# A change to a kernel

A Trainium2 kernel in raw Bass. Each change is traced through the code before it is run; then its result is given, and at the end why.

## The inputs

From the reference program:

~~~python
kernel_name = 'mk_macaron_d1_jaxref_r8_9c23ff'
~~~

The reference program's inputs, by name, type and shape:

~~~text
L0_attn_x: float32 [4, 512, 256]
L0_attn_Wqkv: float32 [256, 768]
L0_attn_bqkv: float32 [768]
L0_attn_Wo: float32 [256, 256]
L0_attn_bo: float32 [256]
L0_ffn_norm_w: float32 [256]
L0_ffn_gate_w: float32 [16, 256]
L0_ffn_gate_b: float32 [16]
L0_ffn_w1: float32 [16, 512, 256]
L0_ffn_b1: float32 [16, 512]
L0_ffn_w2: float32 [16, 256, 256]
L0_ffn_b2: float32 [16, 256]
~~~

## The kernel

This version passes the check below. Parts that the changes do not touch are left out, as marked.

~~~python
import math
import concourse.bass as bass
from concourse import mybir
from contextlib import ExitStack
f32 = mybir.dt.float32
f16 = mybir.dt.float16
bf16 = mybir.dt.bfloat16
u32 = mybir.dt.uint32
i32 = mybir.dt.int32
ALU = mybir.AluOpType
ACT = mybir.ActivationFunctionType
AX = mybir.AxisListType
P = 128
B, SEQ, H = 4, 512, 256
T = B * SEQ
NT = T // P
TPB = SEQ // P
HC = H // P
# ... lines 19 to 21 left out
ROW = H + E
GELU_LIMIT = 7.0 / (1.0 + math.exp(-1.702 * 7.0))
HEADS, D = 16, 16
HG = P // 32
QG = HEADS // HG
# ... lines 27 to 29 left out
WS = 2.0 ** 6
S = TS * WS
MASKED = -1e30
def build(nc, x, wqkv, bias_qk, bv, wo, bo, query_rows, key_rows, norm_w, gate_w, gate_b, w1, b1, w2, b2, out):
    ctx = ExitStack()
# ... lines 35 to 44 left out
    def keep(name, shape, dt=f32):
        return ctx.enter_context(nc.sbuf_tensor(name, shape, dt))
    def spread(vector, n=P):
        return vector.rearrange("(a n) -> a n", a=1).broadcast_to([n, vector.shape[0]])
    def chained(eng, s, start=0):
        count = [start]
        def step(instruction):
            count[0] += 1
            instruction.then_inc(s, 1)
            eng.wait_ge(s, count[0])
        return step
    def hold(eng):
        eng.sem_inc(holds, 1)
    def rounds(eng, count, emit):
        emit(0)
        with eng.Fori(1, count) as i:
            emit(i)
    def later(n, first):
        return not isinstance(n, int) or n >= first
    def rsqrt(dve, step, out_, var, shifted, root, newton, to_root, rooted, value):
        dve.tensor_scalar(shifted, var, EPS, None, ALU.add).then_inc(to_root, 1)
# ... lines 66 to 71 left out
    with ctx:
        x_rows = [nc.dram_tensor(f"x_rows{m}", ((E + 1) * REGION, ROW), u32, kind="Internal").ap() for m in range(2)]
        y_rows = [nc.dram_tensor(f"y_rows{m}", (K * T, H), f32, kind="Internal").ap() for m in range(2)]
        X = keep("X", [P, NT, H])
# ... lines 76 to 79 left out
        ones16 = keep("ones16", [P, P], f16)
        ident = keep("ident", [P, P])
        ident16 = keep("ident16", [P, P], f16)
        before = keep("before", [P, P], f16)
        normw = keep("normw", [P, H])
        gatew = keep("gatew", [P, HC, E])
        gateb = keep("gateb", [P, E])
        iota_e = keep("iota_e", [P, E])
        region = keep("region", [P, E])
        kth = keep("kth", [P, K])
# ... lines 90 to 96 stand in the diff
                def tmp(name, shape, dt=f32):
                    return own.enter_context(nc.sbuf_tensor(f"{name}_m{m}", shape, dt))
                ev = lambda name: sem(f"{name}_{m}")
                NU, NR, NX, NY, NS = 4, 8, 8, 4, 6
# ... lines 101 to 105 left out
                mv = tmp("mv", [P, NT, 2])
# ... lines 107 to 116 left out
                row = tmp("row", [P, NR, ROW], u32)
# ... lines 118 to 141 left out
                rows = tmp("rows", [P, NX, 2 * H], f16)
# ... lines 143 to 166 left out
                with nc.Block() as block:
                    @block.sync
                    def _(sp):
# ... lines 170 to 174 left out
                        def load_rows(n):
# ... lines 176 to 179 left out
                            if n >= NX:
                                sp.wait_ge(ev("turned"), n - NX + 1)
# ... lines 182 to 184 left out
                            sp.dma_start(rows[:, c, :], x_rows[m].bitcast(f16)[bass.ds(row0, P), 0:2 * H]).then_inc(loaded[c], 16)
                            cells = x_rows[m].rearrange("r c -> (r c)")
                            sp.dma_start(goal[:, c, :], cells[bass.ds(cell, P * ROW)]
                                         .rearrange("(p c) -> p c", p=P)[:, 0:1],
                                         allow_slow_non_contiguous=True).then_inc(loaded[c], 16)
# ... lines 190 to 194 left out
                        if m == 0:
                            for n in range(B):
# ... lines 197 to 199 left out
                                if n == 0:
                                    for dst, src in ((normw[:, :], spread(norm_w)), (gateb[:, :], spread(gate_b)),
                                                     (gatew[:, :, :], gate_w)):
                                        sp.dma_start(dst, src).then_inc(ev("inputs_loaded"), 16)
                            sp.wait_ge(ev("bias_zeroed"), 1)
                            for at in (0, 32):
                                sp.dma_start(bias_raw[at:at + E, 0:2 * INNER], b1).then_inc(ev("b_loaded"), 16)
# ... lines 207 to 465 left out
                    def _(dve):
# ... lines 467 to 557 left out
                        def weigh(g):
                            some = slice(g * TPB, (g + 1) * TPB)
                            dve.wait_ge(ev("exps"), g + 1)
                            step(dve.tensor_reduce(total[:, some], ex[:, some, :], AX.X, ALU.add))
                            step(dve.tensor_scalar(total[:, some], total[:, some], 2.0 * S * WS, None, ALU.mult))
                            step(dve.reciprocal(total[:, some], total[:, some]))
                            step(dve.tensor_tensor(gate[:, some, :], ex[:, some, :],
                                                   total[:, some].unsqueeze(2).broadcast_to([P, TPB, K]), ALU.mult))
                        def slots():
# ... lines 567 to 584 left out
                            dve.tensor_tensor(slot[:, 1:2], slot[:, 1:2], slot[:, 2:3], ALU.add).then_inc(ev("slot"), 1)
# ... lines 586 to 594 left out
                        def h_out(n):
# ... lines 596 to 599 left out
                            dve.scalar_tensor_tensor(h[:, n % 2, :], p[:, n % 2, :], GELU_LIMIT, b[:, n % 2, :],
                                                     ALU.min, ALU.mult).then_inc(ev("h"), 1)
# ... lines 602 to 616 left out
                        def combine(n):
                            dve.wait_ge(y_back[n], 64)
                            for k in range(K):
                                for t in range(TPB):
# ... lines 621 to 625 left out
                                    add = dve.scalar_tensor_tensor(X[:, i, :], back[:, n % 2, k, t, :], gate[:, i, k:k + 1],
                                                                   X[:, i, :], ALU.mult, ALU.add)
                                    add.then_inc(ev("summed"), 1)
# ... lines 629 to 678 left out
                                residual((s - 24) // 2)
                        for n in range(B):
                            combine(n)
        def attention():
# ... lines 683 to 702 stand in the diff
                    w_raw = w_flat[:, :].rearrange("p (k n) -> p k n", k=HC)
                    w16 = part("w16", [P, 2, HC, 3 * H], f16)
                    bqk = part("bqk", [P, 4])
                    bvs = part("bvs", [P, H])
                    stats = part("stats_a", [P, NT, 6])
                    mv = part("mv_a", [P, NT, 2])
                    rz, shifted, root, newton = (part(f"{n}_a", [P, NT]) for n in ("rz", "shifted", "root", "newton"))
                    z = part("z_a", [P, TPB, H])
                    zT = part("zT", [P, 2, HC, SEQ], f16)
                    value = w_flat[:, 0:2 * SEQ].rearrange("p (a n) -> p a n", a=2)
                    hi = w_flat[:, 2 * SEQ:].bitcast(f16).rearrange("p (a n) -> p a n", a=2)
                    lo = part("qk_lo", [P, 2, SEQ], f16)
                    stored = [s("qk_stored0"), s("qk_stored1")]
                    block = mine.enter_context(nc.Block())
                    X4 = X[:, :, :].rearrange("p (b t) h -> p b t h", t=TPB)
                    @block.sync
                    def _(sp):
# ... lines 720 to 764 stand in the diff
                            dve.bn_stats(stats[:, i, :], X[:, i, :]).then_inc(s("stats"), 1)
                        for i in range(NT):
                            dve.wait_ge(s("stats"), i + 1)
                            dve.bn_aggr(mv[:, i, :], stats[:, i, :]).then_inc(s("moments"), 1)
                        dve.wait_ge(s("moments"), NT)
# ... lines 770 to 787 stand in the diff
                                dve.tensor_tensor(zT[:, 1, k, :], bank[k][:, :], zT[:, 0, k, :], ALU.subtract)\
# ... lines 789 to 829 stand in the diff
                                        pe.wait_ge(s("z"), b * TPB + t + 1)
# ... lines 831 to 840 stand in the diff
                                for k in range(HC):
                                    for r, w in PRODUCTS:
                                        mm = pe.matmul(bank[2 + n % 2][:, :], w16[:, w, k, n * P:(n + 1) * P],
                                                       zT[:, r, k, :], start=(k == 0 and r == 0 and w == 0),
# ... lines 845 to 972 stand in the diff
                            pe.wait_ge(s("oT"), b * QG + QG)
                            if pair:
# ... lines 975 to 1093 stand in the diff
        end_phase()
        moe(1)
        end_phase()
def kernel(L0_attn_x, L0_attn_Wqkv, L0_attn_bqkv, L0_attn_Wo, L0_attn_bo, L0_ffn_norm_w, L0_ffn_gate_w,
           L0_ffn_gate_b, L0_ffn_w1, L0_ffn_b1, L0_ffn_w2, L0_ffn_b2):
    import numpy as np
# ... lines 1100 to 1107 left out
    def parts(a):
        found = []
        for _ in range(3):
            found.append(a.astype(np.float16))
            a = a - found[-1]
        return found
    slopes = np.float32(2.0 ** (-np.arange(HEADS) / 2)).astype(np.float64)[:, None]
    place, start = np.arange(SEQ) % P, np.arange(SEQ) // P * P
    key_rows = parts(4 * slopes * (place - P // 2))
    query_rows = [np.ones((HEADS, SEQ), np.float16)] * 3
# ... lines 1118 to 1123 stand in the diff
    w1 = w1.reshape(E, H, INNER, 2).transpose(0, 1, 3, 2)
    w1 = w1.reshape(E, HC, P, 2 * INNER).transpose(0, 2, 1, 3)
    w2 = np.asarray(L0_ffn_w2).transpose(0, 2, 1).reshape(E, 2, P, H).transpose(0, 2, 1, 3)
    arrays = {
        "x": np.asarray(L0_attn_x).reshape(T, H),
        "wqkv": chunks(np.asarray(L0_attn_Wqkv)),
        "bias_qk": bqkv[0:2 * H].reshape(4, P).T,
        "bv": bqkv[2 * H:],
        "wo": chunks(heads_at_32(np.asarray(L0_attn_Wo))),
# ... lines 1133 to 1145 left out
    for name, a in arrays.items():
        a = np.ascontiguousarray(a)
        feeds[f"in_{name}"] = a
        args.append(nc.dram_tensor(f"in_{name}", a.shape, mybir.dt.from_np(a.dtype), kind="ExternalInput").ap())
# ... lines 1150 to 1153 left out
~~~

## The check

Each version is built for the chip and then run in the instruction-level simulator with its race detector on. The run must end, and the outputs must be finite and agree with the reference within bounds. A version can fail by a data race, a semaphore race, a deadlock, NaN or inf, wrong values, a read of memory that it has not written, or a refusal by the build. The simulator fills memory that was never written with NaN and refuses most reads of bytes that still belong to an earlier tile.

## Change 1, to the kernel above

~~~diff
--- before.py
+++ after.py
@@ -90,7 +90,8 @@
         tok = keep("tok", [P, NT])
         place = keep("place", [P, 1])
         pad = keep("pad", [P, ROW], u32)
-        bank = [ctx.enter_context(nc.psum_tensor(f"bank{i}", [P, 512], f32)) for i in range(8)]
+        banks = ctx.enter_context(nc.psum_tensor("banks", [P, 8, 512], f32))
+        bank = [banks[:, i, :] for i in range(8)]
         bank16 = [b[:, :].bitcast(f16) for b in bank]
         def moe(m):
             with ExitStack() as own:
@@ -683,20 +684,21 @@
             with ExitStack() as own:
                 def tmp(name, shape, dt=f32, where=own):
                     return where.enter_context(nc.sbuf_tensor(name, shape, dt))
-                qk_dram = nc.dram_tensor("qk_split", (B, 2, 2, HEADS, D, SEQ), f16, kind="Internal").ap()
-                stacks = [tmp(f"{n}_stack", [P, HEADS, SEQ], f16) for n in ("q", "k")]
+                R, HALF = 3 * D, P // 2
+                qk_dram = nc.dram_tensor("qk_split", (B, 2, R, HEADS, SEQ), f16, kind="Internal").ap()
+                stacks = [tmp(f"{n}_stack", [P, HEADS // 2, SEQ], f16) for n in ("q", "k")]
                 DV = D + 1
                 v = tmp("v", [P, NT, HEADS, DV])
                 bos = tmp("bos", [P, H])
                 s = lambda name: sem(f"att_{name}")
                 stack_loaded = [s(f"stack_loaded{g}") for g in range(QG)]
-                PARTS = ((0, 0, 1), (0, 1, 0))
+                PLACES = (((0, 1), (2,)), ((0, 2), (1,)))
                 def load_stacks(sp, b, g):
                     for c in range(2):
-                        for r in range(3):
-                            src = qk_dram[bass.ds(b, 1), c, PARTS[c][r], g * HG:(g + 1) * HG]
-                            sp.dma_start(stacks[c][r * D:(r + 1) * D, g * HG:(g + 1) * HG, :],
-                                         src.rearrange("o h d n -> d (o h) n")).then_inc(stack_loaded[g], 16)
+                        for half in range(2):
+                            src = qk_dram[b, c, :, g * HG + half:(g + 1) * HG:2, :]
+                            sp.dma_start(stacks[c][half * HALF:half * HALF + R, 2 * g:2 * g + 2, :], src)\
+                              .then_inc(stack_loaded[g], 16)
                 with ExitStack() as mine:
                     part = lambda name, shape, dt=f32: tmp(name, shape, dt, mine)
                     w_flat = part("w_raw", [P, HC * 3 * H])
@@ -720,45 +722,41 @@
                         sp.dma_start(w_raw, wqkv).then_inc(s("w_loaded"), 16)
                         for dst, src in ((bqk[:, :], bias_qk), (bvs[:, :], spread(bv)), (bos[:, :], spread(bo))):
                             sp.dma_start(dst, src).then_inc(s("loaded"), 16)
-                        sp.wait_ge(s("stacks_zeroed"), 2)
-                        R = key_rows.shape[0]
                         for stack, src in zip(stacks, (query_rows, key_rows)):
-                            sp.dma_start(stack[3 * D:3 * D + R, :, :], src).then_inc(s("loaded"), 16)
-                        def emit(b):
+                            for half in range(2):
+                                sp.dma_start(stack[half * HALF + R:(half + 1) * HALF, :, :], src[:, half::2, :])\
+                                  .then_inc(s("loaded"), 16)
+                        for b in range(B):
                             for n in range(4):
                                 c, g = n // 2, n % 2
-                                for part_, tile, ready in ((0, hi, s("qk_hi")), (1, lo, s("qk_lo"))):
+                                for places, tile, ready in zip(PLACES[c], (hi, lo), (s("qk_hi"), s("qk_lo"))):
                                     sp.wait_ge(ready, b * 4 + n + 1)
-                                    sp.dma_start(qk_dram[bass.ds(b, 1), c, part_, g * 8:(g + 1) * 8]
-                                                 .rearrange("o h d n -> (o h d) n"), tile[:, n % 2, :])\
-                                      .then_inc(stored[n % 2], 16)
-                            if isinstance(b, int):
+                                    for r in places:
+                                        dst = qk_dram[b, c, r * D:(r + 1) * D, g * 8:(g + 1) * 8, :]
+                                        sp.dma_start(dst.rearrange("d h n -> h d n"), tile[:, n % 2, :])\
+                                          .then_inc(stored[n % 2], 16)
+                            if b == 0:
                                 for j in range(2):
-                                    sp.wait_ge(stored[j], 64)
+                                    sp.wait_ge(stored[j], 96)
                                 for g in range(QG):
                                     load_stacks(sp, 0, g)
-                        rounds(sp, B, emit)
                         for j in range(2):
-                            sp.wait_ge(stored[j], B * 64)
-                        sp.wait_ge(s("loaded"), 16 * 5)
+                            sp.wait_ge(stored[j], B * 96)
+                        sp.wait_ge(s("loaded"), 16 * 7)
                     @block.gpsimd
                     def _(pool):
-                        for stack in stacks:
-                            pool.memset(stack[:, :, :], 0.0).then_inc(s("stacks_zeroed"), 1)
-                        pool.wait_ge(s("loaded"), 16 * 5)
-                        def emit(b):
+                        pool.wait_ge(s("loaded"), 16 * 7)
+                        for b in range(B):
                             for n in range(4):
-                                if later(b * 4 + n, 2) if isinstance(b, int) else True:
-                                    pool.wait_ge(stored[n % 2], b * 64 + n // 2 * 32)
+                                if b * 4 + n >= 2:
+                                    pool.wait_ge(stored[n % 2], b * 96 + n // 2 * 48)
                                 pool.wait_ge(s("qk_hi"), b * 4 + n + 1)
-                                hold(pool)
                                 pool.tensor_tensor(lo[:, n % 2, :], value[:, n % 2, :], hi[:, n % 2, :], ALU.subtract)\
                                     .then_inc(s("qk_lo"), 1)
                             pool.wait_ge(s("z"), b * TPB + TPB)
                             for t in range(TPB):
-                                Xt = X4[:, bass.ds(b, 1), t]
-                                pool.tensor_tensor(Xt, Xt, bos[:, :].rearrange("p (o h) -> p o h", o=1), ALU.add)
-                        rounds(pool, B, emit)
+                                Xt = X[:, b * TPB + t, :]
+                                pool.tensor_tensor(Xt, Xt, bos[:, :], ALU.add)
                     @block.vector
                     def _(dve):
                         for i in range(NT):
@@ -770,18 +768,17 @@
                         rsqrt(dve, chained(dve, s("rz_steps")), rz[:, :], mv[:, :, 1], shifted[:, :], root[:, :],
                               newton[:, :], s("to_root"), s("rooted"), 1)
                         dve.memset(v[:, :, :, D:], 1.0).then_inc(s("ones"), 1)
-                        for o in (4, 5):
-                            dve.memset(bank[o][:, :], 1.0).then_inc(s("banks_filled"), 1)
+                        dve.memset(bank[6][:, :], 1.0).then_inc(s("banks_filled"), 1)
                         dve.wait_ge(s("w_hi"), 1)
                         dve.scalar_tensor_tensor(w16[:, 1], w_raw, WS, w16[:, 0], ALU.mult, ALU.subtract)\
                            .then_inc(s("w_lo"), 1)
-                        dve.wait_ge(s("loaded"), 16 * 5)
-                        def emit(b):
-                            if later(b, 1):
+                        dve.wait_ge(s("loaded"), 16 * 7)
+                        for b in range(B):
+                            if b:
                                 dve.wait_ge(s("z_turned"), b * HC)
                             for t in range(TPB):
-                                one = bass.ds(b * TPB + t, 1)
-                                dve.tensor_scalar(z[:, t:t + 1, :], X[:, one, :], mv[:, one, 0], rz[:, one],
+                                i = b * TPB + t
+                                dve.tensor_scalar(z[:, t, :], X[:, i, :], mv[:, i, 0:1], rz[:, i:i + 1],
                                                   ALU.subtract, ALU.mult).then_inc(s("z"), 1)
                             for k in range(HC):
                                 dve.wait_ge(s("zT_hi"), b * HC + k + 1)
@@ -789,41 +786,38 @@
                                    .then_inc(s("zT_lo"), 1)
                             for n in range(4):
                                 dve.wait_ge(s("qk_product"), b * 4 + n + 1)
-                                if later(b, 1) or n >= 2:
+                                if b * 4 + n >= 2:
                                     dve.wait_ge(s("qk_lo"), b * 4 + n - 1)
-                                    hold(dve)
                                 dve.tensor_scalar(value[:, n % 2, :], bank[2 + n % 2][:, :], 1.0 / WS, bqk[:, n:n + 1],
                                                   ALU.mult, ALU.add).then_inc(s("value"), 1)
                             for t in range(TPB):
                                 dve.wait_ge(s("v_product"), b * TPB + t + 1)
                                 dve.scalar_tensor_tensor(
-                                    v[:, bass.ds(b * TPB + t, 1), :, 0:D],
-                                    bank[6 + t % 2][:, 0:H].rearrange("p (o h d) -> p o h d", o=1, d=D), 1.0 / WS,
-                                    bvs[:, :].rearrange("p (o h d) -> p o h d", o=1, d=D), ALU.mult, ALU.add)\
+                                    v[:, b * TPB + t, :, 0:D],
+                                    bank[4 + t % 2][:, 0:H].rearrange("p (h d) -> p h d", d=D), 1.0 / WS,
+                                    bvs[:, :].rearrange("p (h d) -> p h d", d=D), ALU.mult, ALU.add)\
                                    .then_inc(s("v"), 1)
-                        rounds(dve, B, emit)
                     @block.scalar
                     def _(act):
                         act.wait_ge(s("to_root"), 1)
                         act.activation(root[:, :], shifted[:, :], ACT.Sqrt).then_inc(s("rooted"), 1)
                         act.wait_ge(s("w_loaded"), 16)
                         act.activation(w16[:, 0], w_raw, ACT.Copy, scale=WS).then_inc(s("w_hi"), 1)
-                        def emit(b):
+                        for b in range(B):
                             for k in range(HC):
                                 act.wait_ge(s("z_turned"), b * HC + k + 1)
                                 act.activation(zT[:, 0, k, :], bank[k][:, :], ACT.Copy).then_inc(s("zT_hi"), 1)
                             for n in range(4):
-                                if later(b, 1) or n >= 2:
-                                    act.wait_ge(stored[n % 2], b * 64 + n // 2 * 32)
+                                if b * 4 + n >= 2:
+                                    act.wait_ge(stored[n % 2], b * 96 + n // 2 * 48)
                                 act.wait_ge(s("value"), b * 4 + n + 1)
                                 act.activation(hi[:, n % 2, :], value[:, n % 2, :], ACT.Copy).then_inc(s("qk_hi"), 1)
-                        rounds(act, B, emit)
                     @block.tensor
                     def _(pe):
                         PRODUCTS = ((0, 0), (0, 1), (1, 0))
-                        def emit(b):
+                        for b in range(B):
                             for k in range(HC):
-                                if k == 0 and later(b, 1):
+                                if k == 0 and b:
                                     pe.wait_ge(s("zT_lo"), b * HC)
                                 for t in range(TPB):
                                     if k == 0:
@@ -831,10 +825,10 @@
                                     mm = pe.transpose(bank[k][:, t * P:(t + 1) * P], z[:, t, k * P:(k + 1) * P],
                                                       ident[:, :])
                                 mm.then_inc(s("z_turned"), 1)
-                            if isinstance(b, int):
+                            if b == 0:
                                 pe.wait_ge(s("w_lo"), 1)
                             for n in range(4):
-                                if later(b, 1) or n >= 2:
+                                if b * 4 + n >= 2:
                                     pe.wait_ge(s("value"), b * 4 + n - 1)
                                 if n == 0:
                                     pe.wait_ge(s("zT_lo"), b * HC + HC)
@@ -845,128 +839,147 @@
                                                        stop=(k == HC - 1 and r == 1))
                                 mm.then_inc(s("qk_product"), 1)
                             for t in range(TPB):
-                                if later(b, 1) or t >= 2:
+                                if b * TPB + t >= 2:
                                     pe.wait_ge(s("v"), b * TPB + t - 1)
                                 for k in range(HC):
                                     for r, w in PRODUCTS:
-                                        mm = pe.matmul(bank[6 + t % 2][:, 0:H], zT[:, r, k, t * P:(t + 1) * P],
+                                        mm = pe.matmul(bank[4 + t % 2][:, 0:H], zT[:, r, k, t * P:(t + 1) * P],
                                                        w16[:, w, k, 2 * H:], start=(k == 0 and r == 0 and w == 0),
                                                        stop=(k == HC - 1 and r == 1))
                                 mm.then_inc(s("v_product"), 1)
-                        rounds(pe, B, emit)
-                probs = tmp("probs", [P, 2, HG, SEQ])
+                NU, U, KS, NO = B * QG, HG * TPB, 2 * TPB, 5
+                MAX_SCALE = 64.0
+                probs = [tmp(f"probs{j}", [P, HG, SEQ - j * P]) for j in range(TPB)]
                 mx = tmp("mx", [P, 2, TPB, HG])
                 wos = tmp("wos", [P, QG, H])
-                maskq = tmp("maskq", [P, P], bf16)
-                maskk = tmp("maskk", [P, P], bf16)
-                identb = tmp("identb", [P, P], bf16)
-                minus = tmp("minus", [P, HG, P], bf16)
+                maskq = tmp("maskq", [P, SEQ])
+                junk = tmp("junk", [P, 3, SEQ], bf16)
+                row_of = [tmp(f"row_of{i}", [P, P], bf16) for i in range(3)]
+                later_than = [tmp(f"later_than{i}", [P, P], bf16) for i in range(3)]
                 spread_sum = tmp("spread_sum", [P, P])
-                maxT = tmp("maxT", [P, 2, SEQ], bf16)
+                maxT = tmp("maxT", [HG, 2, SEQ], f16)
                 v_near = tmp("v_near", [P, 2, TPB, HG, DV])
-                oT = tmp("oT", [P, QG, SEQ])
-                re = tmp("re", [P, SEQ])
-                U = HG * TPB
-                by_query = lambda k: (k // TPB, k % TPB)
-                by_key = lambda k: (k // HG, k % HG)
-                ahead = {k: [u for u in range(U) if u * 12 // U == k] for k in range(U)}
-                def batches(eng, emit):
-                    emit(0)
-                    with eng.Fori(1, B - 1) as b:
-                        emit(b)
-                    emit(B - 1)
-                def follows(b, g):
-                    return not isinstance(b, int) or b * QG + g + 1 < B * QG
+                oT = tmp("oT", [P, NO, SEQ])
+                sums = tmp("sums", [P, 2, D])
+                inverse = tmp("inverse", [P, 2, D])
+                max_placed = [s("max_placed0"), s("max_placed1")]
+                sums_out = [s("sums_out0"), s("sums_out1")]
+                inverse_back = [s("inverse_back0"), s("inverse_back1")]
+                by_query = lambda u: (u // TPB, u % TPB)
+                by_key = lambda k: (k // 2, k % 2)
+                sum_rows = lambda n: oT[D::32, n % NO, :]
                 with nc.Block() as block:
                     @block.gpsimd
                     def _(pool):
                         made = s("tables")
-                        for tile in (maskq, maskk, identb, minus, spread_sum, maxT):
-                            pool.memset(tile[:], 0.0).then_inc(made, 1)
-                        pool.wait_ge(made, 6)
-                        pool.affine_select(maskq[:, :], maskq[:, :], [[-1, P]], ALU.is_ge, MASKED, 0, 1).then_inc(made, 1)
-                        pool.affine_select(maskk[:, :], maskk[:, :], [[1, P]], ALU.is_ge, MASKED, 0, -1).then_inc(made, 1)
-                        pool.affine_select(identb[:, :], identb[:, :], [[-1, P]], ALU.not_equal, 1.0, 0, 1)\
+                        for tile in (maskq, spread_sum, *row_of, *later_than):
+                            pool.memset(tile[:, :], 0.0).then_inc(made, 1)
+                        pool.wait_ge(made, 8)
+                        pool.affine_select(maskq[:, SEQ - P:], maskq[:, SEQ - P:], [[-1, P]], ALU.is_ge, MASKED, 0, 1)\
                             .then_inc(made, 1)
-                        pool.affine_select(minus[:, :, :], minus[:, :, :], [[-1, HG], [0, P]], ALU.not_equal, -1.0, 0, 1)\
-                            .then_inc(made, 1)
+                        for i, at in enumerate((0, HALF, -HALF)):
+                            pool.affine_select(row_of[i][:, :], row_of[i][:, :], [[1, P]], ALU.not_equal, 1.0, -at, -1)\
+                                .then_inc(made, 1)
+                            pool.affine_select(later_than[i][:, :], later_than[i][:, :], [[1, P]], ALU.is_ge, MASKED, -at, -1)\
+                                .then_inc(made, 1)
                         pool.affine_select(spread_sum[:, :].rearrange("p (c r) -> p c r", r=32),
                                            spread_sum[:, :].rearrange("p (c r) -> p c r", r=32),
                                            [[-32, HG], [0, 32]], ALU.not_equal, 1.0, -D, 1).then_inc(made, 1)
-                        def emit(b):
-                            for g in range(QG):
-                                n = b * QG + g
-                                if later(n, 2):
-                                    pool.wait_ge(s("weighed"), (n - 1) * TPB)
-                                pool.tensor_copy(v_near[:, g % 2].rearrange("p (o t) h d -> p o t h d", o=1),
-                                                 v[:, :, g * HG:(g + 1) * HG, :]
-                                                 .rearrange("p (b t) h d -> p b t h d", t=TPB)[:, bass.ds(b, 1)])\
-                                    .then_inc(s("v_near"), 1)
-                        rounds(pool, B, emit)
+                        for n in range(NU):
+                            b, g = n // QG, n % QG
+                            if n >= 2:
+                                pool.wait_ge(s("weighed"), (n - 1) * TPB)
+                            pool.tensor_copy(v_near[:, n % 2], v[:, b * TPB:(b + 1) * TPB, g * HG:(g + 1) * HG, :])\
+                                .then_inc(s("v_near"), 1)
                     @block.sync
                     def _(sp):
+                        def place_max(n):
+                            sp.wait_ge(s("maxT"), n + 1)
+                            if n >= QG:
+                                sp.wait_ge(s("scores_k"), (n - QG) * KS + KS)
+                            g = n % QG
+                            for half in range(2):
+                                row = half * HALF + HALF - 1
+                                sp.dma_start(stacks[0][row:row + 1, 2 * g:2 * g + 2, :], maxT[half::2, n % 2, :])\
+                                  .then_inc(max_placed[n % 2], 16)
                         sp.dma_start(wos[:, :, :], wo).then_inc(s("wo_loaded"), 16)
-                        with sp.Fori(1, B) as b:
-                            for g in range(QG):
-                                sp.wait_ge(s("scores_k"), ((b - 1) * QG + g + 1) * U)
-                                hold(sp)
-                                load_stacks(sp, b, g)
-                        for g in range(QG):
-                            sp.wait_ge(stack_loaded[g], B * 96)
+                        place_max(0)
+                        for n in range(NU + 1):
+                            if n + 1 < NU:
+                                place_max(n + 1)
+                            if n >= 1:
+                                k = n - 1
+                                sp.wait_ge(s("o_copied"), k + 1)
+                                if k >= 2:
+                                    sp.wait_ge(s("inverse"), k - 1)
+                                sp.dma_start(sums[:, k % 2, :], sum_rows(k)).then_inc(sums_out[k % 2], 16)
+                                sp.wait_ge(s("inverse"), k + 1)
+                                sp.dma_start(sum_rows(k), inverse[:, k % 2, :]).then_inc(inverse_back[k % 2], 16)
+                            if n + QG < NU:
+                                sp.wait_ge(s("scores_k"), (n + 1) * KS)
+                                load_stacks(sp, (n + QG) // QG, n % QG)
                     @block.tensor
                     def _(pe):
-                        def score_q(b, g, u):
-                            n = b * QG + g
+                        def score_q(n, u):
+                            g = n % QG
                             c, i = by_query(u)
-                            h = g * HG + c
                             if u == 0:
-                                pe.wait_ge(stack_loaded[g], b * 96 + 96)
-                            if later(n, 1) or u >= 2:
+                                pe.wait_ge(stack_loaded[g], n // QG * 64 + 64)
+                            if n * U + u >= 2:
                                 pe.wait_ge(s("max"), n * U + u - 1)
-                            o = bank[u % 2]
-                            pe.matmul(o[:, 0:(i + 1) * P], stacks[0][:, h, i * P:(i + 1) * P],
-                                      stacks[1][:, h, 0:(i + 1) * P], start=True, stop=False, skip_group_check=True)
-                            pe.matmul(o[:, i * P:(i + 1) * P], identb[:, :], maskq[:, :], start=False, stop=True,
-                                      skip_group_check=True).then_inc(s("scores_q"), 1)
-                        def turn_max(n, g):
+                            at, pair = c % 2 * HALF, 2 * g + c // 2
+                            pe.matmul(bank[u % 2][:, 0:(i + 1) * P], stacks[0][at:at + HALF - 1, pair, i * P:(i + 1) * P],
+                                      stacks[1][at:at + HALF - 1, pair, 0:(i + 1) * P], start=True, stop=True)\
+                              .then_inc(s("scores_q"), 1)
+                        def turn_max(n):
                             pe.wait_ge(s("max"), n * U + U)
+                            if n >= 4:
+                                pe.wait_ge(s("oT"), n - 3)
+                            if n >= 7:
+                                pe.wait_ge(s("x"), (n - 3) // QG * 2)
                             for i in range(TPB):
-                                mm = pe.transpose(bank[6][0:HG, i * P:(i + 1) * P], mx[:, g % 2, i, :], ident[:, :])
+                                mm = pe.transpose(bank[7][0:HG, i * P:(i + 1) * P], mx[:, n % 2, i, :], ident[:, :])
                             mm.then_inc(s("max_turned"), 1)
-                        def score_k(n, g, u):
-                            j, c = by_key(u)
-                            h, W = g * HG + c, SEQ - j * P
-                            if u == 0:
-                                pe.wait_ge(s("maxT"), n + 1)
-                            if later(n, 1) or u >= 2:
-                                pe.wait_ge(s("exp"), n * U + u - 1)
-                            o = bank[2 + u % 2]
-                            pe.matmul(o[:, 0:W], stacks[1][:, h, j * P:(j + 1) * P], stacks[0][:, h, j * P:],
-                                      start=True, stop=False, skip_group_check=True)
-                            pe.matmul(o[:, 0:W], minus[:, c, :], maxT[:, g % 2, j * P:], start=False, stop=False,
-                                      skip_group_check=True)
-                            pe.matmul(o[:, 0:P], identb[:, :], maskk[:, :], start=False, stop=True,
-                                      skip_group_check=True).then_inc(s("scores_k"), 1)
-                        def weigh(b, n, g, j):
+                        def score_k(n, k):
+                            g = n % QG
+                            j, pl = by_key(k)
+                            W, pair = SEQ - j * P, 2 * g + pl
+                            if k == 0:
+                                pe.wait_ge(max_placed[n % 2], n // 2 * 32 + 32)
+                            if n * KS + k >= 2:
+                                pe.wait_ge(s("exp"), n * KS + k - 1)
+                            o = [bank[2 + k % 2 * 2 + half] for half in range(2)]
+                            rows = [slice(half * HALF, half * HALF + HALF) for half in range(2)]
+                            for half in range(2):
+                                pe.matmul(o[half][:, 0:W], stacks[1][rows[half], pair, j * P:(j + 1) * P],
+                                          stacks[0][rows[half], pair, j * P:], start=True, stop=False,
+                                          skip_group_check=True)
+                            for half in range(2):
+                                pe.matmul(o[half][:, 0:HALF], row_of[2 * half][rows[half], :],
+                                          later_than[2 * half][rows[half], 0:HALF], start=False, stop=False,
+                                          skip_group_check=True)
+                            for half in range(2):
+                                mm = pe.matmul(o[half][:, 0:P], row_of[1 - half][rows[half], :],
+                                               later_than[1 - half][rows[half], :], start=False, stop=True,
+                                               skip_group_check=True)
+                            mm.then_inc(s("scores_k"), 1)
+                        def weigh(n, j):
                             if j == 0:
                                 pe.wait_ge(s("v_near"), n + 1)
-                            pe.wait_ge(s("exp"), n * U + (j + 1) * HG)
-                            if j == 0 and later(n, 2):
-                                pe.wait_ge(s("o_copied"), n - 1)
+                                if n:
+                                    pe.wait_ge(s("o_copied"), n)
+                            pe.wait_ge(s("exp"), n * KS + 2 * j + 2)
                             for c in range(HG):
-                                mm = pe.matmul(bank[4 + g % 2][32 * c:32 * c + DV, j * P:],
-                                               v_near[:, g % 2, j, c, :],
-                                               probs[:, j % 2, c, 0:SEQ - j * P], start=(j == 0), stop=(j == TPB - 1),
+                                mm = pe.matmul(bank[6][32 * c:32 * c + DV, j * P:], v_near[:, n % 2, j, c, :],
+                                               probs[j][:, c, :], start=(j == 0), stop=(j == TPB - 1),
                                                tile_position=(0, 32 * c), skip_group_check=True)
                             mm.then_inc(s("weighed"), 1)
-                        def spread_sums(b, g):
-                            n = b * QG + g
-                            pe.wait_ge(s("o_copied"), n + 1)
-                            if later(n, 1):
-                                pe.wait_ge(s("re"), n * 4)
-                            if g == 0 and later(b, 1):
-                                pe.wait_ge(s("x"), b * 2)
-                            pe.matmul(bank[7][:, :], spread_sum[:, :], oT[:, g, :], start=True, stop=True)\
+                        def spread_sums(n, turned):
+                            pe.wait_ge(inverse_back[n % 2], n // 2 * 16 + 16)
+                            pe.wait_ge(s("maxT"), turned)
+                            if n:
+                                pe.wait_ge(s("oT"), n)
+                            pe.matmul(bank[7][:, :], spread_sum[:, :], oT[:, n % NO, :], start=True, stop=True)\
                               .then_inc(s("sums_spread"), 1)
                         def project_out(b, pair):
                             pe.wait_ge(s("wo_loaded"), 16)
@@ -975,119 +988,108 @@
                                 pe.wait_ge(s("x"), b * 2 + 1)
                             for t in (2 * pair, 2 * pair + 1):
                                 for g in range(QG):
-                                    mm = pe.matmul(bank[7][:, t % 2 * H:(t % 2 + 1) * H], oT[:, g, t * P:(t + 1) * P],
+                                    mm = pe.matmul(bank[7][:, t % 2 * H:(t % 2 + 1) * H],
+                                                   oT[:, (b * QG + g) % NO, t * P:(t + 1) * P],
                                                    wos[:, g, :], start=(g == 0), stop=(g == QG - 1),
                                                    skip_group_check=True)
                             mm.then_inc(s("out_product"), 1)
-                        def emit(b):
-                            for g in range(QG):
-                                n = b * QG + g
-                                if g == 0 and isinstance(b, int) and b == 0:
-                                    pe.wait_ge(s("tables"), 11)
-                                    for u in range(U):
-                                        score_q(b, 0, u)
-                                    turn_max(n, g)
-                                for k in range(U):
-                                    score_k(n, g, k)
-                                    if follows(b, g):
-                                        for u in ahead[k]:
-                                            score_q(b + (g + 1) // QG, (g + 1) % QG, u)
-                                        if k == 14:
-                                            turn_max(n + 1, (g + 1) % QG)
-                                    if k in (5, 9, 13):
-                                        weigh(b, n, g, (k - 5) // 4)
-                                    if later(n, 1):
-                                        bp = b if g else b - 1
-                                        if k == 1:
-                                            weigh(bp, n - 1, (g - 1) % QG, TPB - 1)
-                                        if k == 4:
-                                            spread_sums(bp, (g - 1) % QG)
-                                        if k in (11, 14) and g == 0:
-                                            project_out(bp, (k - 11) // 3)
-                            if isinstance(b, int) and b == B - 1:
-                                weigh(b, n, g, TPB - 1)
-                                spread_sums(b, g)
-                                for pair in range(2):
-                                    project_out(b, pair)
-                        batches(pe, emit)
+                        pe.wait_ge(s("tables"), 16)
+                        for u in range(U):
+                            score_q(0, u)
+                        turn_max(0)
+                        for u in range(U):
+                            score_q(1, u)
+                        for n in range(NU + 2):
+                            for k in range(KS):
+                                if n < NU:
+                                    score_k(n, k)
+                                if n + 2 < NU:
+                                    score_q(n + 2, 2 * k)
+                                    score_q(n + 2, 2 * k + 1)
+                                if k == 1 and n + 1 < NU:
+                                    turn_max(n + 1)
+                                if k == 1 and 1 <= n <= NU:
+                                    weigh(n - 1, 2)
+                                    weigh(n - 1, 3)
+                                if k == 3 and 2 <= n:
+                                    spread_sums(n - 2, min(n + 2, NU))
+                                if k == 5 and n < NU:
+                                    weigh(n, 0)
+                                if k == 7 and n < NU:
+                                    weigh(n, 1)
+                                if k in (4, 6) and n >= QG + 1 and n % QG == 1:
+                                    project_out(n // QG - 1, (k - 4) // 2)
                     @block.scalar
                     def _(act):
-                        def rows_of_max(n, g):
+                        def rows_of_max(n):
                             act.wait_ge(s("max_turned"), n + 1)
-                            act.activation(maxT[0:HG, g % 2, :], bank[6][0:HG, :], ACT.Copy).then_inc(s("maxT"), 1)
-                        def copy_o(b, g):
-                            act.wait_ge(s("weighed"), (b * QG + g) * TPB + TPB)
-                            if g == 0 and later(b, 1):
-                                act.wait_ge(s("out_product"), b * 2)
-                            act.activation(oT[:, g, :], bank[4 + g % 2][:, :], ACT.Copy).then_inc(s("o_copied"), 1)
-                        def emit(b):
-                            for g in range(QG):
-                                n = b * QG + g
-                                if g == 0 and isinstance(b, int) and b == 0:
-                                    act.wait_ge(s("tables"), 11)
-                                    rows_of_max(n, g)
-                                for k in range(U):
-                                    j, c = by_key(k)
-                                    act.wait_ge(s("scores_k"), n * U + k + 1)
-                                    if c == 0 and (later(n, 1) or j >= 2):
-                                        act.wait_ge(s("weighed"), n * TPB + j - 1)
-                                    act.activation(probs[:, j % 2, c, 0:SEQ - j * P], bank[2 + k % 2][:, 0:SEQ - j * P],
-                                                   ACT.Exp, scale=0.25).then_inc(s("exp"), 1)
-                                    if k == 14 and follows(b, g):
-                                        rows_of_max(n + 1, (g + 1) % QG)
-                                    if k == 2 and later(n, 1):
-                                        copy_o(b if g else b - 1, (g - 1) % QG)
-                            if isinstance(b, int) and b == B - 1:
-                                copy_o(b, g)
-                        batches(act, emit)
+                            if n >= 2:
+                                act.wait_ge(max_placed[n % 2], n // 2 * 32)
+                            act.activation(maxT[:, n % 2, :], bank[7][0:HG, :], ACT.Copy, scale=1.0 / MAX_SCALE)\
+                               .then_inc(s("maxT"), 1)
+                        def exp(n, k):
+                            j, pl = by_key(k)
+                            act.wait_ge(s("scores_k"), n * KS + k + 1)
+                            if pl == 0 and n:
+                                act.wait_ge(s("weighed"), (n - 1) * TPB + j + 1)
+                            first = 2 + k % 2 * 2
+                            act.activation(probs[j][:, 2 * pl:2 * pl + 2, :], banks[:, first:first + 2, 0:SEQ - j * P],
+                                           ACT.Exp, scale=0.25).then_inc(s("exp"), 1)
+                        def copy_o(n):
+                            act.wait_ge(s("weighed"), n * TPB + TPB)
+                            if n >= NO:
+                                act.wait_ge(s("x"), (n - NO) // QG * 2 + 2)
+                            act.activation(oT[:, n % NO, :], bank[6][:, :], ACT.Copy).then_inc(s("o_copied"), 1)
+                        rows_of_max(0)
+                        for n in range(NU + 1):
+                            for k in range(KS):
+                                if n < NU:
+                                    exp(n, k)
+                                if k == 1 and n + 1 < NU:
+                                    rows_of_max(n + 1)
+                                if k == 2 and n >= 1:
+                                    copy_o(n - 1)
                     @block.vector
                     def _(dve):
-                        def take_max(n, g, u):
+                        def take_max(n, u):
                             c, i = by_query(u)
+                            W = (i + 1) * P
                             dve.wait_ge(s("scores_q"), n * U + u + 1)
-                            if u == 0 and later(n, 2):
+                            if u == 0 and n >= 2:
                                 dve.wait_ge(s("max_turned"), n - 1)
-                            dve.tensor_reduce(mx[:, g % 2, i, c:c + 1], bank[u % 2][:, 0:(i + 1) * P], AX.X, ALU.max)\
-                               .then_inc(s("max"), 1)
-                        def invert(n, q):
-                            if q == 0:
-                                dve.wait_ge(s("sums_spread"), n + 1)
-                                if later(n, 1):
-                                    dve.wait_ge(s("oT"), n)
-                            dve.reciprocal(re[:, q * P:(q + 1) * P], bank[7][:, q * P:(q + 1) * P])\
-                               .then_inc(s("re"), 1)
-                        def divide(n, g):
-                            dve.wait_ge(s("re"), n * 4 + 4)
-                            dve.tensor_tensor(oT[:, g, :], oT[:, g, :], re[:, :], ALU.mult).then_inc(s("oT"), 1)
+                            if n * U + u >= 3:
+                                dve.wait_ge(s("max"), n * U + u - 2)
+                            dve.tensor_tensor_reduce(junk[:, (n * U + u) % 3, 0:W], bank[u % 2][:, 0:W], maskq[:, SEQ - W:], 1.0, -3e38,
+                                                     ALU.add, ALU.max, mx[:, n % 2, i, c:c + 1]).then_inc(s("max"), 1)
+                        def invert(n):
+                            dve.wait_ge(sums_out[n % 2], n // 2 * 16 + 16)
+                            if n >= 2:
+                                dve.wait_ge(inverse_back[n % 2], n // 2 * 16)
+                            dve.reciprocal(inverse[:, n % 2, :], sums[:, n % 2, :]).then_inc(s("inverse"), 1)
+                        def divide(n):
+                            dve.wait_ge(s("sums_spread"), n + 1)
+                            dve.tensor_tensor(oT[:, n % NO, :], oT[:, n % NO, :], bank[7][:, :], ALU.mult)\
+                               .then_inc(s("oT"), 1)
                         def add_out(b, pair):
                             dve.wait_ge(s("out_product"), b * 2 + pair + 1)
-                            Xt = X[:, bass.ds(b * TPB + 2 * pair, 2), :]
+                            Xt = X[:, b * TPB + 2 * pair:b * TPB + 2 * pair + 2, :]
                             dve.tensor_tensor(Xt, Xt, bank[7][:, :].rearrange("p (t h) -> p t h", t=2), ALU.add)\
                                .then_inc(s("x"), 1)
-                        def emit(b):
-                            for g in range(QG):
-                                n = b * QG + g
-                                if g == 0 and isinstance(b, int) and b == 0:
-                                    for u in range(U):
-                                        take_max(0, 0, u)
-                                for k in range(U):
-                                    if follows(b, g):
-                                        for u in ahead[k]:
-                                            take_max(n + 1, (g + 1) % QG, u)
-                                    if later(n, 1):
-                                        if k in (5, 6, 7, 8):
-                                            invert(n - 1, k - 5)
-                                        if k == 9:
-                                            divide(n - 1, (g - 1) % QG)
-                                        if k in (12, 15) and g == 0:
-                                            add_out(b - 1, (k - 12) // 3)
-                            if isinstance(b, int) and b == B - 1:
-                                for q in range(4):
-                                    invert(n, q)
-                                divide(n, g)
-                                for pair in range(2):
-                                    add_out(b, pair)
-                        batches(dve, emit)
+                        dve.wait_ge(s("tables"), 16)
+                        for n in range(2):
+                            for u in range(U):
+                                take_max(n, u)
+                        for n in range(NU + 2):
+                            for k in range(KS):
+                                if n + 2 < NU:
+                                    take_max(n + 2, 2 * k)
+                                    take_max(n + 2, 2 * k + 1)
+                                if k == 3 and n >= 2:
+                                    divide(n - 2)
+                                if k == 6 and 1 <= n <= NU:
+                                    invert(n - 1)
+                                if k in (4, 6) and n >= QG + 1 and n % QG == 1:
+                                    add_out(n // QG - 1, (k - 4) // 2)
         moe(0)
         end_phase()
         attention()
@@ -1118,6 +1120,8 @@
     for q in range(TPB):
         key_rows += parts(4 * slopes * (start - q * P))
         query_rows += [np.broadcast_to((start == q * P).astype(np.float16), (HEADS, SEQ))] * 3
+    key_rows.append(np.full((HEADS, SEQ), -64.0, np.float16))
+    query_rows.append(np.zeros((HEADS, SEQ), np.float16))
     key_rows, query_rows = np.stack(key_rows), np.stack(query_rows)
     bqkv = np.asarray(L0_attn_bqkv)
     w1 = np.asarray(L0_ffn_w1).transpose(0, 2, 1)
~~~

### Trace

1. The hunks in order.
 - Eight PSUM tensors become one `banks` [P, 8, 512], with `bank[i]` as views.
 - Stacks shrink to [P, 8, SEQ], two heads per column; `qk_dram` becomes (B, 2, 48, HEADS, SEQ); `load_stacks` changes.
 - Phase one: constant rows go to rows 48..63 and 112..127; `stored` steps of 48; loops unrolled; V products in banks 4/5; bank 6 filled with 1.0.
 - Phase two: new `probs[j]`, `maskq`, `junk`, `row_of`, `later_than`, `maxT`, `sums`, `inverse`, five-slot `oT`; new semaphores `max_placed`, `sums_out`, `inverse_back`, `inverse`; all engine loops rewritten.
 - Host: one more key row (-64) and query row (0).

2. PSUM view. The 8 banks take 16 KiB per partition, the whole of PSUM, as before. `banks[:, first:first + 2, 0:SEQ - j * P]` is one ScalarE read of two banks; the Trainium skill's advanced details state that one instruction may read several banks. SBUF falls: stacks lose 16384 bytes, while probs add 4096, junk 3072, maskq 1792 and oT 2048, so no space sum is needed.

3. Stack rows. Does every row that is read get written, with the memset gone? `load_stacks` writes 48 rows at 0 and 64. Constants write `half * HALF + R:(half + 1) * HALF`, 16 rows. The host makes 3 + 4·3 + 1 = 16. Head h goes to half h%2, pair h//2; `src[:, half::2, :]`, `g * HG + half:(g + 1) * HG:2` and `at, pair = c % 2 * HALF, 2 * g + c // 2` agree. `PLACES` gives q (hi, hi, lo) against k (hi, lo, hi), the same three products. All 128 rows are covered.

4. Phase-one counts. Each n issues 2 hi and 1 lo DMA, 48; two n per slot per batch, 96. At b=0, n=2 ScalarE and GpSimd wait 48; at b=1, n=0 they wait 96; last, b=3, n=3: 288+48. Could n=2's own increments meet the wait early? They are issued after `qk_hi`, which ScalarE raises only after seeing 48. `loaded` is 3+4 DMAs, 16*7. The store's destination is [8, 16, 512] against a tile of [128, 512]: the flat order (h, d, n) agrees. Whether the builder accepts unequal shapes of equal size is not printed. V products alternate banks 4 and 5 under `s("v")`. The removed `hold` calls accompanied loop waits; each wait itself is still printed.

5. Masks. `row_of[i]` is 1 where col = p + at; `later_than[i]` is MASKED where col < p + at. For half 0 (p 0..63), at=0 gives keys 0..63 and at=64 gives keys 64..127. For half 1 (p 64..127), index 2 (at=-64) gives keys 0..63, index 0 gives 64..127. The causal mask is complete. `maskq[:, SEQ - W:]` puts the triangle over the last 128 columns of width W. Table increments: 8 memsets, then 1+6+1 selects, 16, as waited.

6. Row tiles. Matmuls on rows 0..63 and 64..127 may run together, and the Trainium skill's PSUM page says two row tiles writing one bank collide. In `score_k` half 0 writes only `o[0]`, half 1 only `o[1]`. In `score_q`, bank u%2 is reused only after `max` reached index u-2. That closes it. All accumulations open with `start=True` over 0:W.

7. The maximum. `score_q` reads `at:at + HALF - 1`, 63 rows, so row 63 or 127 may be written by `place_max` meanwhile. Query row holds max/64, key row -64, so the product is -max. The f16 rounding is common to all keys of one query and cancels in the division. `place_max(n)` for n≥4 waits `scores_k` (n-4)*8+8, the last reader of that row. `max_placed` gets 32 per n; `score_k(2,0)` waits 64 on slot 0.

8. Bank 7 has three writers. Is `turn_max(1)` ahead of the read of `turn_max(0)`? `score_k(0,0)` before it waits `max_placed[0]`≥32, after `maxT`≥1. `spread_sums(n-2)` at iteration n waits `maxT`≥n+2, covering `turn_max(n+1)`. `turn_max(7)`, iteration 6, waits oT≥4 (divide(3), from iteration 5) and x≥2 (`add_out(0)`, both pairs). `turn_max(11)` waits x≥4. At n=17 `spread_sums(15)` waits oT≥15, then `project_out(3)` waits oT≥16. Every reuse is ordered.

9. Bank 6. `copy_o` reads all 128 partitions, but matmuls write 17 of each 32. The others hold 1.0 from `dve.memset(bank[6][:, :], 1.0)`; phase one no longer uses bank 6 otherwise. `weigh(n, 0)` waits `o_copied`≥n. Finite.

10. oT slots and the round trip. `copy_o(5)` reuses slot 0 and waits x≥2; `copy_o(9)` (slot 4, last held by batch 1) waits x≥4, raised at iteration 9 while the copy is at 10. Sums go out after `o_copied`, come back after `inverse`, and `spread_sums` waits `inverse_back`. `sums` slot reuse waits `inverse`≥k-1; `inverse` reuse waits `inverse_back` n//2*16. [4, 512] to [128, 16] and back use the same flat order, so row 32c+16 ends with its own reciprocals. The DMA page warns against non-leading dims that step partitions; both written SBUF patterns step partitions in dim 0 only.

11. Probs, mx, junk, v_near. `exp(n)` for j waits `weighed`≥(n-1)*4+j+1; `weigh(n-1, 3)` is at k=1 of iteration n, before exp needs k=6. mx slot waits `max_turned`≥n-1. junk index i waits max≥i-2, which frees i-3. v_near waits `weighed` (n-1)*4. `load_stacks` for n+4 waits `scores_k` (n+1)*8; the scores_q readers precede through `max`. `stack_loaded` gets 4·16=64 per batch.

12. Cycles. Iteration n: SyncE places max n+1 (ScalarE k=1), then waits `o_copied` n (ScalarE k=2, needing TensorE k=1), then `inverse` n (VectorE k=6). VectorE's k=3 divide(n-2) needs `inverse_back` of n-2, from SyncE's iteration n-1. `add_out` k=6 stands behind `invert(n-1)`, whose inputs do not need TensorE's k=6. At the end n=16 inverts 15 and n=17 divides it. No ring forms.

13. New instruction: `tensor_tensor_reduce` has one PSUM input, a bf16 `junk` output and an fp32 accumulator by max; no sum is narrowed. Its builder checks are not printed.

14. Weighing. No race, cycle or wrong value was found. The riskiest new access is bank 7's sharing, closed by `pe.wait_ge(s("maxT"), turned)` with the `oT` and `x` waits in `turn_max`. The remaining doubt is the builder: reshaping DMAs and the new reduction. A pass is forecast.

Verdict before the run: it passes the check (chance of passing: 77 in 100).

### Result

The version passed the check. It also gave the right result on a Trainium2 chip.

## Why change 1 passed

A near version failed with a data race:

~~~text
RaceCondition: Single-core race (core 0)
WRITE(junk) without proper synchronization with prior op WRITE(junk) which is DVE instruction #752, but this WRITE is only synchronized with DVE instructions through #751.
Prior Instruction I-16842 : DVE TENSOR_TENSOR_REDUCE_ADD_MAX wait:S[att_scores_q]>=1 out=[dt.bfloat16@junk_set:[[512, 128], [1, 128]], dt.float32@mx_set:[[32, 128], [1, 1]]] in=[dt.float32@banks_set:[[4096, 128], [1, 128]], dt.float32@maskq_set+384:[[512, 128], [1, 128]], -300000000000000000000000000000000000000, 1] isa_opcode=174 verify=True op_name=TENSOR_TENSOR_REDUCE_ADD_MAX rd1_en=True subdim=0 shape=CustomDveShape.TTSS imm2=0.0 row=1 perf_max=0 stateful=False 
[cut]
~~~

From that version to this one:

~~~diff
--- before.py
+++ after.py
@@ -854,5 +854,5 @@
                 wos = tmp("wos", [P, QG, H])
                 maskq = tmp("maskq", [P, SEQ])
-                junk = tmp("junk", [P, SEQ], bf16)
+                junk = tmp("junk", [P, 3, SEQ], bf16)
                 row_of = [tmp(f"row_of{i}", [P, P], bf16) for i in range(3)]
                 later_than = [tmp(f"later_than{i}", [P, P], bf16) for i in range(3)]
@@ -1058,5 +1058,7 @@
                             if u == 0 and n >= 2:
                                 dve.wait_ge(s("max_turned"), n - 1)
-                            dve.tensor_tensor_reduce(junk[:, 0:W], bank[u % 2][:, 0:W], maskq[:, SEQ - W:], 1.0, -3e38,
+                            if n * U + u >= 3:
+                                dve.wait_ge(s("max"), n * U + u - 2)
+                            dve.tensor_tensor_reduce(junk[:, (n * U + u) % 3, 0:W], bank[u % 2][:, 0:W], maskq[:, SEQ - W:], 1.0, -3e38,
                                                      ALU.add, ALU.max, mx[:, n % 2, i, c:c + 1]).then_inc(s("max"), 1)
                         def invert(n):
~~~

The easiest place to break is `take_max`. Each `tensor_tensor_reduce` must write a full elementwise output as well as its maximum, so VectorE issues scratch writes into `junk` one after another.

The near version sent them all to `junk[:, 0:W]`. Its message names WRITE(junk) against DVE instruction #752 and says the later write is synchronized only through #751. The prior's `scores_q` wait of 1 marks it as unit 0; the later write is likely unit 1. So the message shows that the checker does not take VectorE queue order as completion. The Trainium skill agrees in part: it says the DRAIN between VectorE operations is not a data-visibility fence.

This version rotates through `(n * U + u) % 3` and, from unit 3 on, runs `dve.wait_ge(s("max"), n * U + u - 2)`. Units 0, 1 and 2 take slots 0, 1 and 2. Unit 3 returns to slot 0 after `max` reaches 1, so unit 0 has completed. Unit 255, the last, waits for 253, which covers unit 252 in its slot. Only VectorE increments `max`, once per unit, so the count identifies the completed units.

The trace in hindsight. Step 11 decided it: "junk index i waits max≥i-2, which frees i-3" is exact, since a count of i-2 covers units 0 to i-3. Step 14 ranked the sharing of bank 7 as riskiest; that reuse is also ordered, but the near run shows `junk` as the place that did break.

Step 13 left the builder's view of `tensor_tensor_reduce` open, and step 14 the reshaping DMAs; the build and the simulator pass settle both, and the separate chip run gave the right result.

No printed line reads `junk`, so wrong output from the near version's race is not shown; no chip run of that version is given.

To carry over. When a VectorE reduction gains an elementwise scratch output, treat that output as a written buffer even if nothing reads it: check that a completion wait or an explicit drain, not queue order, separates two writes to the same slot.
